# A change to a kernel

A Trainium2 kernel in raw Bass. Each change is traced through the code before it is run; then its result is given, and at the end why.

## The inputs

From the reference program:

~~~python
kernel_name = 'mk_flamingo_gated_d4_seqx_r4_de1ee5'
~~~

The reference program's inputs, by name, type and shape:

~~~text
x: float32 [8, 256, 256]
ctx_1024: float32 [8, 256, 256]
mask_Bx1xSxS2_ik1: int32 [8, 1, 256, 256]
g_xattn: float32 [4]
g_ffn: float32 [4]
L0_ffn_routing_token: float32 [256]
L0_ffn_light_gamma: float32 [256]
L0_ffn_light_w1: float32 [256, 128]
L0_ffn_light_b1: float32 [128]
L0_ffn_light_w2: float32 [128, 256]
L0_ffn_light_b2: float32 [256]
L0_ffn_heavy_gamma: float32 [256]
L0_ffn_heavy_w1: float32 [256, 1024]
L0_ffn_heavy_b1: float32 [1024]
L0_ffn_heavy_w2: float32 [1024, 256]
L0_ffn_heavy_b2: float32 [256]
L1_xattn_Wq: float32 [256, 256]
L1_xattn_bq: float32 [256]
L1_xattn_Wk: float32 [256, 256]
L1_xattn_bk: float32 [256]
L1_xattn_Wv: float32 [256, 256]
L1_xattn_bv: float32 [256]
L1_xattn_Wo: float32 [256, 256]
L1_xattn_bo: float32 [256]
L1_ffn_Wr: float32 [256, 8]
L1_ffn_W1: float32 [8, 256, 1024]
L1_ffn_b1: float32 [8, 1024]
L1_ffn_W2: float32 [8, 1024, 256]
L1_ffn_b2: float32 [8, 256]
L2_xattn_W_q: float32 [256, 256]
L2_xattn_W_k: float32 [256, 256]
L2_xattn_W_v: float32 [256, 256]
L2_xattn_W_o: float32 [256, 256]
L2_xattn_b_o: float32 [256]
L2_ffn_norm_weight: float32 [256]
L2_ffn_gate_w: float32 [8, 256]
L2_ffn_w1: float32 [8, 512, 256]
L2_ffn_b1: float32 [8, 512]
L2_ffn_w2: float32 [8, 256, 512]
L2_ffn_b2: float32 [8, 256]
L3_xattn_Wq: float32 [256, 256]
L3_xattn_bq: float32 [256]
L3_xattn_Wkv: float32 [256, 512]
L3_xattn_bkv: float32 [512]
L3_xattn_Wo: float32 [256, 256]
L3_xattn_bo: float32 [256]
L3_ffn_w1: float32 [1024, 256]
L3_ffn_conv_w: float32 [1024, 1, 3]
L3_ffn_conv_b: float32 [1024]
L3_ffn_w2: float32 [256, 1024]
~~~

## The kernel

This version passes the check below. Parts that the changes do not touch are left out, as marked.

~~~python
from contextlib import ExitStack
import numpy as np
import concourse.bass as bass
from concourse import mybir
F32 = mybir.dt.float32
F32R = mybir.dt.float32r
BF16 = mybir.dt.bfloat16
I32 = mybir.dt.int32
U32 = mybir.dt.uint32
ALU = mybir.AluOpType
ACT = mybir.ActivationFunctionType
AX = mybir.AxisListType
ds = bass.ds
P = 128
B, S, D = 8, 256, 256
HEADS, DH = 16, 16
T = B * S
TILES = T // P
KC = D // P
GROUPS = T // 512
# ... lines 21 to 23 left out
LAYERS = 4
EXPERTS = 8
# ... lines 26 to 35 left out
NJ = {0: 9, 1: 8, 2: 4}
NT = 2 * T // P + EXPERTS - 1
# ... lines 38 to 40 left out
FED = {0: T // P, 1: 2 * T // P, 2: 2 * T // P, 3: T // P}
AHEAD = 8
LATE = (AHEAD, AHEAD + 5, T // P + AHEAD, 2 * T // P + 2, NT)
# ... lines 44 to 50 stand in the diff
OUT = {0: B, 1: B, 2: B, 3: B}
Q3P = 12
V_STEPS = (0, 6, 13, 17)
# ... lines 54 to 64 left out
    at = 0
# ... lines 66 to 72 left out
def build(nc, io, upto=8):
    ctx = ExitStack()
    with ctx:
        def sb(name, shape, dt=F32, stack=ctx):
            return stack.enter_context(nc.sbuf_tensor(name, shape, dt))
        def sem(name, n=None):
            if n is None:
                return ctx.enter_context(nc.semaphore(name))
            return [ctx.enter_context(nc.semaphore(f"{name}{i}")) for i in range(n)]
        x_res = sb("x_res", [P, TILES, D])
        wide = sb("wide", [P, KC * T])
# ... lines 84 to 100 left out
        gt = sb("gt", [P, 16, TILES])
        eq = sb("eq", [P, 2, TILES, 8])
        picked = sb("picked", [P, TILES, 8], BF16)
        ones_b = sb("ones_b", [P, P], BF16)
        tri_b = sb("tri_b", [P, P], BF16)
# ... lines 106 to 112 stand in the diff
        gone = sb("gone", [P, 2])
# ... lines 114 to 120 stand in the diff
        wslots = wslot[:].rearrange("p s n -> p (s n)")
        def col(name, i=0, parts=P):
            return cols[0:parts, COLS[name][0] + i:COLS[name][0] + i + 1]
        at = ExitStack()
# ... lines 125 to 166 left out
        fs = ExitStack()
# ... lines 168 to 172 left out
        xg = sb("xg", [P, 2, D], F32, fs)
        xh = sb("xh", [P, 2, KC, P], F32R, fs)
        xl = sb("xl", [P, 2, KC, P], F32R, fs)
        hn = sb("hn", [P, 8 * P], F32, fs)
        hh = sb("hh", [P, 8, P], F32R, fs)
        hl = sb("hl", [P, 8, P], F32R, fs)
        bb = sb("bb", [P, 3 * BIAS], F32, fs)
        tile_of = sb("tile_of", [P, 2, TILES], F32, fs)
# ... lines 181 to 186 stand in the diff
        def tile_in(i, p):
            if isinstance(i, int) and 2 <= i < AHEAD:
                return wide[:, T - (AHEAD - i) * D:T - (AHEAD - i - 1) * D]
            return xg[:, p]
        def landed(l, n):
            first, last = LATE[1] - LATE[0], LATE[4] - LATE[3]
            if n == 0:
                return late_in[0], 16 * ((first + last) * (l - 1) + first)
            if n == 3:
                return late_in[0], 16 * (first + last) * l
            return late_in[n], 16 * (LATE[n + 1] - LATE[n]) * l
        def home(i):
# ... lines 199 to 204 stand in the diff
                         for r in range(3))
        def place(e):
# ... lines 207 to 216 left out
        yg = wslots.rearrange("p (r d) -> p r d", d=D)
# ... lines 218 to 221 left out
        size = wide[:].rearrange("p (c t) -> p c t", t=512)
        def probs_at(t, h):
            return probs[:, 2 * (t % 2) + h, :] if t % 4 < 2 else probs2[:, 2 * (t % 2) + h, :]
        def biases(l, e):
# ... lines 226 to 233 stand in the diff
        x_in = sem("x_in", GROUPS)
        consts = sem("consts")
# ... lines 236 to 240 left out
        wproj_in, ctx_in = sem("wproj_in"), sem("ctx_in", GROUPS)
# ... lines 242 to 256 left out
        route_v = [None] + sem("route_v", 2)
# ... lines 258 to 261 left out
        y_mm, y_done = {0: sem("y0_mm"), 3: sem("y3_mm")}, sem("y_done", LAYERS)
        bias_in, pos_mm, placed, tables = sem("bias_in"), sem("pos_mm"), sem("placed"), sem("tables")
        pre_done, split_hi, split_done, late_in = sem("pre_done"), sem("split_hi"), sem("split_done"), sem("late_in", 3)
        xt_out, hot_done, idx_mm, idx_done, xq_in = sem("xt_out"), sem("hot_done"), sem("idx_mm"), sem("idx_done"), sem("xq_in", 2 + (AHEAD - 2) // 2)
# ... lines 266 to 272 stand in the diff
        diag_done, cv_mm = sem("diag_done"), sem("cv_mm")
        amx_mm, hrow_mm, q3_rows = sem("amx_mm"), sem("hrow_mm"), sem("q3_rows")
# ... lines 275 to 298 left out
            return parts[n][:, DH * r:DH * r + DH].rearrange("h d c t -> (d c) h t")[:, :, g * 512:(g + 1) * 512]
        def hid_bank(p):
# ... lines 301 to 308 stand in the diff
            if u in (3, 5, 7) and g >= 2:
                return (xn2f if u == 7 else xn2)[:, g - 2]
            return xng[:, g % 2]
        block = ctx.enter_context(nc.Block())
        @block.sync
        def _(sp):
            def load_ctx(g):
                sp.dma_start(ctx_at(g), io["ctxT"][:, g * 512:(g + 1) * 512].rearrange("(c p) t -> p c t", p=P)
                             ).then_inc(ctx_in[g], 16)
            for g in range(GROUPS):
                sp.dma_start(x_res[:, 4 * g:4 * g + 4, :],
                             io["x"][g * 512:(g + 1) * 512, :].rearrange("(t p) d -> p t d", p=P)).then_inc(x_in[g], 16)
                if g == 0:
                    sp.dma_start(ident[:], io["ident"]).then_inc(const_in, 16)
                    sp.dma_start(cols[:], io["cols"]).then_inc(const_in, 16)
                load_ctx(g)
            def store_k(l, g):
                sp.wait_ge(khi_done, GROUPS * l + g + 1)
                sp.wait_ge(klo_done, GROUPS * l + g + 1)
                for r, part in enumerate((k_hi(g), k_lo(g))):
                    sp.dma_start(rows_of(1, r, g), part.bitcast(F32)).then_inc(k_out[g % 2], 16)
            def store_q(l, g):
                sp.wait_ge(qhi_done, GROUPS * l + g + 1)
                sp.wait_ge(qlo_done, GROUPS * l + g + 1)
# ... lines 333 to 339 stand in the diff
                             io["W2_3"].rearrange("(j p) d -> p j d", p=P)).then_inc(w0_in, 16)
            def load_proj(l):
                sp.wait_ge(xo_done[l - 1], B)
                sp.dma_start(wproj[:], io[f"wproj_{l}"].rearrange("w (c p) n -> p w c n", p=P)
                             ).then_inc(wproj_in, 16)
                sp.dma_start(bob[:], io[f"bo_{l}"]).then_inc(wproj_in, 16)
            for l in lo_l:
                if l in (1, 2):
                    if l == 2:
                        sp.wait_ge(lg_mm, GROUPS + 1)
                    sp.dma_start(wg[:], io[f"wg_{l}"].rearrange("(c p) e -> p c e", p=P)).then_inc(wg_in, 16)
# ... lines 351 to 358 left out
                if l == 0:
                    def load_v(g):
                        sp.dma_start(v_in[:, 4 * g:4 * g + 4, :],
                                     io["ctx"][g * 512:(g + 1) * 512, :].rearrange("(t p) d -> p t d", p=P)).then_inc(x_in[g], 16)
# ... lines 363 to 389 left out
                if l == 0:
                    w1 = wslots[:, 0:KC * NJ[0] * P].rearrange("p (c h) -> p c h", c=KC)
                    w2 = wslots[:, KC * NJ[0] * P:W0].rearrange("p (j d) -> p j d", d=D)
                    for k, n in enumerate(W0_STEPS):
# ... lines 394 to 398 left out
                        if k < 4:
                            h = slice(k % 2 * W0 // 8, (k % 2 + 1) * W0 // 8)
                            sp.dma_start(w1[:, k // 2, h], io["W1_0"][k // 2 * P:(k // 2 + 1) * P, h]).then_inc(w0_in, 16)
                        else:
                            j = 3 * (k - 4)
                            sp.dma_start(w2[:, j:j + 3, :],
                                         io["W2_0"][j * P:(j + 3) * P, :].rearrange("(j p) d -> p j d", p=P)).then_inc(w0b_in, 16)
                if not ffn(l):
                    continue
                if l == 0:
                    sp.wait_ge(xo_done[0], B)
                    sp.dma_start(b2b[:], io["b2_0"]).then_inc(later_in, 16)
# ... lines 411 to 445 stand in the diff
                    sp.dma_start(io["out"].rearrange("(t p) d -> p t d", p=P)[:, 4 * g:4 * g + 4, :],
                                 x_res[:, 4 * g:4 * g + 4, :]).then_inc(out_done, 16)
                sp.wait_ge(out_done, 16 * GROUPS)
            else:
# ... lines 450 to 453 left out
                sp.dma_start(io["out"].rearrange("(t p) d -> p t d", p=P), x_res[:]).then_inc(out_done, 16)
                sp.wait_ge(out_done, 16)
        @block.gpsimd
        def _(pool):
# ... lines 458 to 470 left out
            def load_stack(l, b, at):
# ... lines 472 to 477 left out
                if at == 0 and b < SLOTS:
                    nc.gpsimd.dma_start(stack[MAXROW:MAXROW + 65:64, b % SLOTS, 1].rearrange("p c n -> p (c n)"),
                                        io["ones_rows"]).then_inc(stack_in[b % SLOTS], 16)
                pool.wait_ge(*stored((q_out, k_out)[of], l, b // 2))
                rows = lambda r, n: stack[64 * h + DH * r:64 * h + DH * (r + n), b % SLOTS, of]
                part = parts[of, h][:, :, b * S:(b + 1) * S]
                first, both = (0, 1) if of else (2, 0)
                nc.gpsimd.dma_start(rows(first, 1), part[0:DH]).then_inc(stack_in[b % SLOTS], 16)
                nc.gpsimd.dma_start(rows(both, 2), part).then_inc(stack_in[b % SLOTS], 16)
# ... lines 487 to 490 left out
            def add_bo(l, b):
# ... lines 492 to 495 left out
                nc.gpsimd.tensor_tensor(x, x, bob[:].unsqueeze(1).broadcast_to([P, 2, D]), ALU.add).then_inc(bias_added, 1)
            def scale_w1(c):
# ... lines 498 to 500 left out
                nc.gpsimd.tensor_scalar(w1[:, c, 0:P], w1[:, c, 0:P], col("gamma_l", c), None, ALU.mult).then_inc(w0_scaled, 1)
                nc.gpsimd.tensor_scalar(w1[:, c, P:], w1[:, c, P:], col("gamma_h", c), None, ALU.mult).then_inc(w0_scaled, 1)
# ... lines 503 to 514 left out
            for l in lo_l:
# ... lines 516 to 518 left out
                if l in (1, 2) and ffn(l):
# ... lines 520 to 522 left out
                    else:
                        pool.wait_ge(y_done[1], FED[1])
# ... lines 525 to 567 left out
                if l == 0 and ffn(0):
                    for q in range(W0_CUTS):
                        lows(1, q)
                    pool.wait_ge(later_in, 64)
# ... lines 572 to 582 left out
                if l in (1, 2) and ffn(l):
                    n = 2 * KC * NJ[l] * P
                    def load_biases(e):
                        nc.gpsimd.dma_start(biases(l, e), io[f"b_{l}"][e * P:(e + 1) * P, :]).then_inc(bias_in, 16)
                    def split(e):
                        slot, late, pieces = e % 2, range(LATE[e - 1], LATE[e]) if e < 5 else (), 2 * CUTS
                        def gather_some(piece):
                            for i in late[piece * len(late) // pieces:(piece + 1) * len(late) // pieces]:
                                gather(i, home(i)).then_inc(late_in[(e - 1) % 3], 16)
                        if e == 4:
                            pool.wait_ge(*landed(l, 0))
                        for q in range(CUTS):
# ... lines 595 to 598 left out
                            nc.gpsimd.tensor_tensor(wh, w, zero[:].broadcast_to([P, n // CUTS]), ALU.add).then_inc(split_hi, 1)
# ... lines 600 to 607 left out
                    def fetch(e):
                        if e == 2:
                            pool.wait_ge(split_done, EXPERTS * (l - 1) + 2)
                        else:
                            pool.wait_ge(tiles_done, pool.value_load(upto_e[0:1, e - 3:e - 2], min_val=1, max_val=2 * NT + 2))
# ... lines 613 to 635 left out
                    pool.wait_ge(idx_done, 2 * l - 1)
                    for i in range(AHEAD):
                        gather(i, tile_in(i, i % 2)).then_inc(xq_in[i if i < 2 else 1 + i // 2], 16)
                    pool.wait_ge(idx_done, 2 * l)
# ... lines 640 to 643 left out
                    for i in range(LATE[0], LATE[1]):
                        gather(i, home(i)).then_inc(late_in[0], 16)
                    for e in range(2, EXPERTS):
                        if e > 2:
# ... lines 648 to 662 stand in the diff
            def transposes(u, g):
                if u in HALVES:
# ... lines 665 to 678 left out
            def keys_values(l, g):
                p = g % 2
                pe.wait_ge(ctx_in[g], 16 * (l + 1))
# ... lines 682 to 699 left out
            def queries(l, g):
                pe.wait_ge(xT_done, GROUPS * (2 * l - 1) + g + 1)
                if l == 1 and g + 1 < GROUPS:
                    transposes(2 * l, g + 1)
                at = q_bank(l, g)
                if at == 4:
                    pe.wait_ge(v_done, GROUPS * (l + 1))
                if g:
                    same = [n for n in range(g) if q_bank(l, n) == at]
                    if same:
                        pe.wait_ge(qlo_done, GROUPS * l + same[-1] + 1)
                for oc in range(KC):
                    for kc in range(KC):
                        mm = pe.matmul(PS[:, at + oc, :], wproj[:, 0, kc, oc * P:(oc + 1) * P],
                                       xnT[:, kc, ds(g * 512, 512)], start=(kc == 0), stop=(kc == KC - 1))
                mm.then_inc(q_mm, 1)
# ... lines 716 to 877 left out
            def to_tokens(l, g):
                pe.wait_ge(lg_done, GROUPS * (l - 1) + g + 1)
                if g == 1:
                    pe.wait_ge(route_v[l], 3)
# ... lines 882 to 900 left out
            def outputs(n, j):
# ... lines 902 to 908 left out
                if j == 0 and n >= 2:
                    pe.wait_ge(y_done[0], 4 * n - 4)
# ... lines 911 to 930 left out
            def sparse(l):
                nj = NJ[l]
                nh = nj // 4
                n0, h0 = NT * (l - 1), NT * (NJ[1] // 4) * (l - 1)
# ... lines 935 to 938 left out
                def a(i, p, turn):
# ... lines 940 to 944 left out
                    else:
                        n = ((NT + 1) // 2 if p == 0 else NT // 2) - AHEAD // 2
                        pe.wait_ge(xg_in[p], 16 * (n * (l - 1) + turn - AHEAD // 2))
                    if not (isinstance(i, int) and n0 + i == 0):
                        pe.wait_ge(xl_done, n0 + i)
# ... lines 950 to 952 left out
                def b(i, q, off):
                    p = q % 2
                    pe.wait_ge(xl_done, n0 + i + 1)
# ... lines 956 to 964 left out
                def d(i):
                    for h in range(nh):
                        pe.wait_ge(gelu_done, h0 + nh * i + h + 1)
                        if not (isinstance(i, int) and n0 + i == 0):
                            pe.wait_ge(hl_done, h0 + nh * i - nh + h + 1 if not (isinstance(i, int) and i == 0) else h0)
# ... lines 970 to 973 left out
                def e(i, q, off):
                    pe.wait_ge(hl_done, h0 + nh * i + nh)
                    pe.wait_ge(e_done, n0 + i + 1)
                    o = PS[:, 5, 0:D]
                    add = lambda x, w: pe.matmul(o, x, w, start=False, stop=True, skip_group_check=True)
                    for j in range(nj):
                        w = ds(off + (KC * nj * P + j * D), D)
                        add(hh[:, j, :], hi[:, w])
                        add(hl[:, j, :], hi[:, w])
                        mm = add(hh[:, j, :], lo[:, w])
                    mm.then_inc(tiles_done, 1)
                pe.wait_ge(route_v[l], ROUTE + 3)
                pe.wait_ge(bias_added, GROUPS)
                every = picked[:].rearrange("p t e -> p (t e)")
                pe.matmul(PS[:, 6, P:2 * P], ones_b[:], every, start=True, stop=True).then_inc(tiles_done, 1)
# ... lines 989 to 1003 left out
                pe.wait_ge(hot_done, 2 * l)
                for j in range(2 * TILES):
# ... lines 1006 to 1012 stand in the diff
                                       xh[:, 0].rearrange("p c t -> p (c t)"), start=(half == 0), stop=True,
                                       skip_group_check=True)
                mm.then_inc(pos_mm, 1)
                def turn(i):
                    d(i - 1)
                    if i < NT:
# ... lines 1019 to 1029 left out
            def quantised():
# ... lines 1031 to 1056 left out
                def output(g):
                    for h in range(2):
                        pe.wait_ge(n2_done, 2 * g + h + 1)
                        if g:
                            pe.wait_ge(y_done[3], 4 * g - 2 + 2 * h)
# ... lines 1062 to 1133 left out
        def _(act):
# ... lines 1135 to 1184 left out
            def queries(l, g):
                act.wait_ge(q_mm, GROUPS * (l - 1) + g + 1)
                act.wait_ge(*stored(q_out, l, g - 2))
                for oc in range(KC):
                    ins = nc.scalar.activation(q_hi(g)[:, oc], PS[:, q_bank(l, g) + oc, :], ACT.Identity,
                                               bias=col(f"bq{l}", oc) if l != 2 else 0.0)
                ins.then_inc(qhi_done, 1)
# ... lines 1192 to 1345 left out
            def sparse(l):
                nh = NJ[l] // 4
                n0, h0 = NT * (l - 1), NT * (NJ[1] // 4) * (l - 1)
# ... lines 1349 to 1388 left out
                def turn(i):
# ... lines 1390 to 1498 left out
        def _(dve):
            nc.vector.memset(nm[:], 0.0).then_inc(consts, 1)
            nc.vector.memset(ones[:], 1.0).then_inc(consts, 1)
            def stats(u, t):
                nc.vector.bn_stats(st6[:, t, :], x_res[:, t, :]).then_inc(ln_s, 1)
# ... lines 1504 to 1506 left out
            def group_variances(u, g):
                dve.wait_ge(ln_s, TILES * u + 4 * g + 4)
                for t in range(4 * g, 4 * g + 4):
                    ins = nc.vector.bn_aggr(mv[:, t, :], st6[:, t, :])
                ins.then_inc(ln_v[u], 1)
                dve.wait_ge(ln_v[u], 8 * g + 1)
                nc.vector.tensor_scalar(sml[:, 0, 4 * g:4 * g + 4], mv[:, 4 * g:4 * g + 4, 1], LN_EPS, None, ALU.add
                                        ).then_inc(ln_v[u], 1)
            def group_scales(u, g):
                q = lambda n: sml[:, n, 4 * g:4 * g + 4]
                k = 8 * g + 2
                def then(ins):
                    nonlocal k
                    k += 1
                    ins.then_inc(ln_v[u], 1)
                    dve.wait_ge(ln_v[u], k)
                dve.wait_ge(ln_a, roots_before(u) + g + 1)
                then(nc.vector.reciprocal(q(2), q(1)))
                then(nc.vector.tensor_tensor(q(3), q(2), q(2), ALU.mult))
                then(nc.vector.tensor_tensor(q(4), q(3), q(0), ALU.mult))
                then(nc.vector.tensor_scalar(q(5), q(4), -0.5, 1.5, ALU.mult, ALU.add))
                then(nc.vector.tensor_tensor(q(8), q(2), q(5), ALU.mult))
                then(nc.vector.scalar_tensor_tensor(q(9), mv[:, 4 * g:4 * g + 4, 0], -1.0, q(8), ALU.mult, ALU.mult))
# ... lines 1530 to 1545 left out
                def then(ins):
                    nonlocal k
                    k += 1
                    ins.then_inc(ln_v[u], 1)
                    dve.wait_ge(ln_v[u], k)
# ... lines 1551 to 1573 left out
                def then(ins):
                    nonlocal k
                    k += 1
                    ins.then_inc(ln_v[1], 1)
                    dve.wait_ge(ln_v[1], k)
# ... lines 1579 to 1594 left out
                def then(ins):
                    nonlocal k
                    k += 1
                    ins.then_inc(ln_v[u], 1)
                    dve.wait_ge(ln_v[u], k)
# ... lines 1600 to 1635 left out
                def then(ins):
                    nonlocal k
                    k += 1
                    ins.then_inc(ln_x, 1)
                    dve.wait_ge(ln_x, k)
# ... lines 1641 to 1657 left out
            def keys_low(l, g):
                dve.wait_ge(khi_done, GROUPS * l + g + 1)
                dve.wait_ge(*stored(k_out, l, g - 2))
                for oc in range(KC):
                    ins = nc.vector.scalar_tensor_tensor(
                        k_lo(g)[:, oc], PS[:, 2 + oc, :], col(f"bk{l}", oc) if l != 2 else 0.0,
                        k_hi(g)[:, oc].bitcast(F32), ALU.add, ALU.subtract)
                ins.then_inc(klo_done, 1)
            def queries(l, g):
                dve.wait_ge(qhi_done, GROUPS * l + g + 1)
                if l or g >= 2:
                    dve.wait_ge(*stored(q_out, l, g - 2))
                if l == 0:
                    nc.vector.tensor_tensor(q_lo(g), PS[:, 2 * g:2 * g + 2, :], q_hi(g).bitcast(F32), ALU.subtract
                                            ).then_inc(qlo_done, 1)
                    return
                for oc in range(KC):
                    ins = nc.vector.scalar_tensor_tensor(
                        q_lo(g)[:, oc], PS[:, q_bank(l, g) + oc, :], col(f"bq{l}", oc) if l != 2 else 0.0,
                        q_hi(g)[:, oc].bitcast(F32), ALU.add, ALU.subtract)
                ins.then_inc(qlo_done, 1)
# ... lines 1679 to 1769 left out
            def centre(l):
                dve.wait_ge(lg_mm, (GROUPS + 1) * (l - 1) + 1)
                for kc in range(KC):
                    ins = nc.vector.scalar_tensor_tensor(wg[:, kc, :], PS[:, 7, 0:EXPERTS], -1.0 / D, wg[:, kc, :], ALU.mult, ALU.add)
                    if l == 1 or kc == KC - 1:
                        ins.then_inc(route_v[l], 1)
            def add_out(l, more):
                if l == 2 and ffn(l):
# ... lines 1778 to 1780 left out
                    ins.then_inc(route_v[l], 1)
# ... lines 1782 to 1812 left out
            def ternary():
                w1f, w2f = wslot[:, 0, 0:2048], wslot[:, 1, 0:2048]
                ts = nc.vector.tensor_scalar
# ... lines 1816 to 1841 left out
            def stats_out0(b):
                dve.wait_ge(xo_done[0], b + 1)
                for t in range(2):
                    nc.vector.bn_stats(st6[:, ds(2 * b + t, 1), :].rearrange("p t n -> p (t n)"),
                                       x_res[:, ds(2 * b + t, 1), :].rearrange("p t d -> p (t d)")).then_inc(ln_s, 1)
# ... lines 1847 to 1853 left out
            def route(l):
                k = 2
                def then(ins):
                    nonlocal k
                    k = k + 1
                    ins.then_inc(route_v[l], 1)
                    dve.wait_ge(route_v[l], k)
                for g in range(GROUPS):
# ... lines 1862 to 1866 left out
                    ts = range(4 * g, 4 * g + 4)
                    then(nc.vector.tensor_copy(lgs[:, 4 * g:4 * g + 4].rearrange("p t e -> p (t e)"), PS[:, logits_bank(g), 0:32]))
                    for t in ts:
                        ins = nc.vector.max(mx8[:, t, :], lgs[:, t, :])
                    then(ins)
                    for t in ts:
                        ins = nc.vector.max_index(ix8[:, t, :], mx8[:, t, :], lgs[:, t, :])
                    then(ins)
                then(nc.vector.tensor_copy(gt[:, 0:2, :], ix8[:, :, 0:2].rearrange("p t k -> p k t")))
# ... lines 1876 to 1881 stand in the diff
                    nonlocal k
                    k += 1
                    ins.then_inc(route_v[l], 1)
                    dve.wait_ge(route_v[l], k)
                tt, ts = nc.vector.tensor_tensor, nc.vector.tensor_scalar
                if l == 1:
                    dve.wait_ge(later_in, 64)
                for m in range(2):
                    nc.vector.tensor_tensor(eq[:, m], iotas[:, 0:8].unsqueeze(1).broadcast_to([P, TILES, 8]),
                                            gt[:, m, :].unsqueeze(2).broadcast_to([P, TILES, 8]), ALU.is_equal
                                            ).then_inc(route_v[l], 1)
                k += 2
                dve.wait_ge(route_v[l], k)
                then(tt(picked[:], eq[:, 0], eq[:, 1], ALU.add))
                assert k == ROUTE + 3
                total, where = scan[:, 0, 0, :], scan[:, 1]
                dve.wait_ge(tiles_done, (NT + 1) * (l - 1) + 1)
# ... lines 1899 to 1904 left out
                for step in (1, 2, 4):
                    nc.vector.tensor_copy(escan[:, 1 - es, 0:step], escan[:, es, 0:step])
                    then(tt(escan[:, 1 - es, step:], escan[:, es, step:], escan[:, es, 0:8 - step], ALU.add))
                    es = 1 - es
                upto = escan[:, es, :]
                then(tt(escan[:, 2, :], upto, escan[:, 3, :], ALU.subtract))
                then(ts(escan[:, 2, :], escan[:, 2, :], float(P), None, ALU.mult))
                dve.wait_ge(pos_mm, 2 * l - 1)
                then(tt(where, PS[:, 7, 0:P].rearrange("p (t e) -> p t e", e=8),
                        escan[:, 2, :].unsqueeze(1).broadcast_to([P, TILES, 8]), ALU.add))
# ... lines 1915 to 1921 stand in the diff
                then(ts(tile_of[:], tile_of[:], MAGIC, -MAGIC, ALU.add, ALU.add))
                then(nc.vector.scalar_tensor_tensor(row_of[:], tile_of[:], -float(P), posf[:], ALU.mult, ALU.add))
                in_tile = eq[:].rearrange("p m t e -> p (m t) e")[:, :, 0:AHEAD]
                tt(in_tile, iotas[:, 0:AHEAD].unsqueeze(1).broadcast_to([P, n, AHEAD]),
                   join(tile_of[:]).unsqueeze(2).broadcast_to([P, n, AHEAD]), ALU.is_equal)
                then(tt(in_row[:], iotas[:].unsqueeze(1).broadcast_to([P, n, P]),
                        join(row_of[:]).unsqueeze(2).broadcast_to([P, n, P]), ALU.is_equal))
# ... lines 1929 to 1935 stand in the diff
                then(ts(gt[:, 4, :], gt[:, 3, :], 1.0, None, ALU.add))
                then(nc.vector.reciprocal(gt[:, 5, :], gt[:, 4, :]))
# ... lines 1938 to 1946 stand in the diff
                    else:
                        then(nc.vector.scalar_tensor_tensor(tile_e[:, e % 2, :], iotas[:, 0:NT], escan[:, es, e:e + 1],
                                                            tile_e[:, 1 - e % 2, :], ALU.is_ge, ALU.add))
                of, third, spot = tile_e[:, 0, :], tile_e[:, 1, :], tile_e[:, 2, :]
                then(ts(of, tile_e[:, 1, :], float(EXPERTS - 1), None, ALU.min))
                then(ts(third, of, 1.0 / 3.0, MAGIC, ALU.mult, ALU.add))
                then(ts(third, third, -MAGIC, -3.0, ALU.add, ALU.mult))
# ... lines 1954 to 1957 left out
                ts(upto_e[:], upto[0:1], 1.0 + (NT + 1) * (l - 1), None, ALU.add).then_inc(tables, 1)
# ... lines 1959 to 1961 left out
            def plan_late(l):
                k, n = PLANNED, 2 * TILES
                def then(ins):
                    nonlocal k
                    k += 1
                    ins.then_inc(route_v[l], 1)
                    dve.wait_ge(route_v[l], k)
                tt, ts = nc.vector.tensor_tensor, nc.vector.tensor_scalar
# ... lines 1970 to 1982 stand in the diff
                t0 = (NT + 1) * (l - 1) + 1
                def a(i, p):
                    dve.wait_ge(xh_done, n0 + i + 1)
# ... lines 1986 to 1992 left out
                def pre(i):
                    off = dve.value_load(table[0:1, 2, ds(i, 1)], min_val=0, max_val=2 * BIAS)
                    if not (isinstance(i, int) and n0 + i == 0):
                        dve.wait_ge(yo_done, n0 + i)
                    nc.vector.tensor_copy(PS[:, 5, 0:D], bb[:, ds(off, D)]).then_inc(e_done, 1)
                def d(i):
                    for h in range(nh):
                        dve.wait_ge(hh_done, h0 + nh * i + h + 1)
                        at = slice(4 * h, 4 * h + 4)
# ... lines 2002 to 2013 stand in the diff
                pre(0)
                plan_late(l)
                for q in range(CUTS):
                    split_low(l, 1, q)
                a(1, 1)
                def turn(i):
# ... lines 2020 to 2026 stand in the diff
                    turn(i)
# ... lines 2028 to 2054 stand in the diff
                queries(l + 1, 2)
                queries(l + 1, 3)
            def feed():
# ... lines 2058 to 2074 left out
            def feed_stats(n):
                dve.wait_ge(y_done[0], 4 * n + 4)
                for t in range(4):
                    stats(2, 4 * n + t)
            def add_feed(n):
                dve.wait_ge(y_mm[0], NJ[0] * (n + 1))
                dve.wait_ge(bias_added, n + 1)
                for t in range(4):
                    x = x_res[:, 4 * n + t, :]
                    nc.vector.scalar_tensor_tensor(x, PS[:, 2 * (n % 2) + t // 2, (t % 2) * D:(t % 2 + 1) * D], tg[:, 4:5], x,
                                                   ALU.mult, ALU.add).then_inc(y_done[0], 1)
            def quantised():
# ... lines 2087 to 2114 left out
                def then(ins):
                    nonlocal k
                    k += 1
                    ins.then_inc(q3_p, 1)
                    dve.wait_ge(q3_p, k)
                def add(g):
                    for t in range(4):
# ... lines 2122 to 2124 left out
                        nc.vector.scalar_tensor_tensor(x, PS[:, t // 2, (t % 2) * D:(t % 2 + 1) * D], q3g[:, g % 2, 1, t:t + 1],
                                                       x, ALU.mult, ALU.add).then_inc(y_done[3], 1)
# ... lines 2127 to 2199 left out
def layout(a):
# ... lines 2201 to 2215 left out
        np.arange(P, dtype=np.float32).reshape(P, 1),
    ]
    ctx = a["ctx_1024"].reshape(T, D)
# ... lines 2219 to 2241 left out
def kernel(**inputs):
# ... lines 2243 to 2246 left out
    io = {name: nc.dram_tensor(name + "_dram", a.shape, mybir.dt.from_np(a.dtype), kind="ExternalInput").ap()
          for name, a in arrays.items()}
    io["out"] = nc.dram_tensor("out_dram", (T, D), F32, kind="ExternalOutput").ap()
# ... lines 2250 to 2252 left out
~~~

## The check

Each version is built for the chip and then run in the instruction-level simulator with its race detector on. The run must end, and the outputs must be finite and agree with the reference within bounds. A version can fail by a data race, a semaphore race, a deadlock, NaN or inf, wrong values, a read of memory that it has not written, or a refusal by the build. The simulator fills memory that was never written with NaN and refuses most reads of bytes that still belong to an earlier tile.

## Change 1, to the kernel above

~~~diff
--- before.py
+++ after.py
@@ -44,7 +44,7 @@
 CUTS = 4
 SPLITS = CUTS * EXPERTS
 ROUTE = 17
-PLANNED = 56
+PLANNED = 59
 BY_GROUP = (0, 4, 6)
 HALVES = (3, 5)
 HALF = {3: 7, 5: 9}
@@ -106,7 +106,6 @@
         scan = sb("scan", [P, 2, TILES, 8])
         escan = sb("escan", [P, 4, 8])
         posf = sb("posf", [P, 2, TILES])
-        pos = sb("pos", [P, 2, TILES], U32)
         tile_e = sb("tile_e", [P, 3, NT])
         table = sb("table", [1, 3, NT], I32)
         upto_e = sb("upto_e", [1, 8], I32)
@@ -114,7 +113,6 @@
         iotas = sb("iotas", [P, P])
         tri = sb("tri", [P, P])
         zero = sb("zero", [P, 1])
-        yo = sb("yo", [P, 2, D])
         q3 = sb("q3", [P, 8])
         ws = ExitStack()
         wslot = sb("wslot", [P, 2, 4096], F32, ws)
@@ -181,6 +179,7 @@
         row_of = sb("row_of", [P, 2, TILES], F32, fs)
         ids = sb("ids", [P, 2 * TILES, 2 * AHEAD], BF16, fs)
         idx = sb("idx", [P, NT], U32, fs)
+        into = sb("into", [P, NT], U32, fs)
         late = sb("late", [P, NT - 4 * AHEAD, D], F32, fs)
         fs.close()
         in_row = wide[:, 2048:4096].bitcast(BF16).rearrange("p (j n) -> p j n", n=P)
@@ -199,6 +198,8 @@
             flat = lambda x: x.rearrange("p a t d -> p (a t d)")
             where = (wide[:, 2048:4096], flat(xng[:]), flat(xn2[:]), late[:].rearrange("p i d -> p (i d)"))[i // AHEAD - 1]
             return where[:, i % AHEAD * D:(i % AHEAD + 1) * D]
+        def result(i):
+            return wide[:, i * D:(i + 1) * D] if i < 2 * AHEAD else home(i)
         rest = NT - AHEAD
         ids_late = hn[:].bitcast(BF16)[:, 0:4 * TILES * rest].rearrange("p (j n) -> p j n", n=2 * rest)
         lgs, mx8, ix8 = (hn[:, r * P:(r + 1) * P].bitcast(F32 if r < 2 else U32).rearrange("p (t e) -> p t e", e=8)
@@ -226,8 +227,8 @@
             return bb[:, place(e) * BIAS:place(e) * BIAS + D + NJ[l] * P]
         def ctx_at(g):
             return xnT[:, :, g * 512:(g + 1) * 512]
-        xt = nc.dram_tensor("x_tokens", (T, D), F32, kind="Internal").ap()
-        ys = nc.dram_tensor("ys_sorted", (NT * P, D), F32, kind="Internal").ap()
+        xt = nc.dram_tensor("x_tokens", (P + T, D), F32, kind="Internal").ap()
+        yt = nc.dram_tensor("y_tokens", (P + 2 * T, D), F32, kind="Internal").ap()
         parts = nc.dram_tensor("qk_parts", (2, 2, 2 * DH, PAIRS, T), F32, kind="Internal").ap()
         PS = ctx.enter_context(nc.psum_tensor("PS", [P, 8, 512], F32))
         const_in, later_in = sem("const_in"), sem("later_in")
@@ -266,7 +267,7 @@
         xg_in, xg_mm, xh_done, xl_done = sem("xg_in", 2), sem("xg_mm"), sem("xh_done"), sem("xl_done")
         e_done, hid_mm, gelu_done = sem("e_done"), sem("hid_mm"), sem("gelu_done")
         ht_mm, hh_done, hl_done = sem("ht_mm"), sem("hh_done"), sem("hl_done")
-        tiles_done, yo_done, ys_out, yg_in = sem("tiles_done"), sem("yo_done"), sem("ys_out", 2), sem("yg_in", 8)
+        tiles_done, yo_done, yt_out, yg_in = sem("tiles_done"), sem("yo_done"), sem("yt_out", 2), sem("yg_in", 2 * GROUPS)
         bias_scaled, bias_added = sem("bias_scaled"), sem("bias_added")
         q3_mm, q3_v, q3_p = sem("q3_mm"), sem("q3_v"), sem("q3_p")
         row_mm, bc_done, tap_done, cv_v, cv_done = sem("row_mm"), sem("bc_done"), sem("tap_done"), sem("cv_v"), sem("cv_done")
@@ -301,8 +302,6 @@
             return 6 if p else 1
         def fed(l):
             return (yo_done, NT * l) if l in (1, 2) else (y_done[l], FED[l])
-        def added(k):
-            return k // 4 * 4 + (1, 3, 2, 4)[k % 4]
         def xn_slot(u, g):
             if u == 1 and g < 2:
                 return xn0[:, g]
@@ -333,7 +332,7 @@
                 for r, part in enumerate((q_hi(g), q_lo(g))):
                     sp.dma_start(rows_of(0, r, g), part.bitcast(F32)).then_inc(q_out[g % 2], 16)
             def load_ternary():
-                sp.wait_ge(y_done[2], 24)
+                sp.wait_ge(y_done[2], 16)
                 sp.dma_start(wslot[:, 0, 0:2048].rearrange("p (c h) -> p c h", c=KC),
                              io["W1_3"].rearrange("(c p) h -> p c h", p=P)).then_inc(w0_in, 16)
                 sp.dma_start(wslot[:, 1, 0:2048].rearrange("p (j d) -> p j d", d=D),
@@ -411,35 +410,32 @@
                     for g in range(GROUPS):
                         load_ctx(g)
                     load_proj(1)
-                    sp.dma_start(ys[2 * T:], io["ctx"][0:NT * P - 2 * T, :]).then_inc(later_in, 16)
+                    sp.dma_start(xt[0:P], io["ctx"][0:P, :]).then_inc(later_in, 16)
                     sp.dma_start(tri[:], io["tri"]).then_inc(later_in, 16)
                     sp.dma_start(iotas[:], io["iotas"]).then_inc(later_in, 16)
                 if l in (1, 2):
                     sp.wait_ge(xo_done[l], B)
                     for g in range(GROUPS):
                         sp.wait_ge(xn_ready, GROUPS * (2 * l + 1) + g + 1)
-                        sp.dma_start(xt[g * 512:(g + 1) * 512, :].rearrange("(t p) d -> p t d", p=P), xn_slot(2 * l + 1, g)
+                        sp.dma_start(xt[P + g * 512:P + (g + 1) * 512, :].rearrange("(t p) d -> p t d", p=P), xn_slot(2 * l + 1, g)
                                      ).then_inc(xt_out, 16)
                     n0 = NT * (l - 1)
                     def load_tile(i, p):
                         sp.wait_ge(xg_mm, n0 + i - AHEAD + 1 if i < AHEAD + 2 else n0 + i - 1)
                         sp.dma_start(xg[:, p], home(i)).then_inc(xg_in[p], 16)
-                    def store_tile(i, p):
-                        sp.wait_ge(yo_done, n0 + i + 1)
-                        sp.dma_start(ys[P * i:P * (i + 1), :], yo[:, p]).then_inc(ys_out[p], 16)
-                    for i in range(AHEAD - 3):
-                        store_tile(i, i % 2)
                     for i in range(AHEAD, NT):
                         if i in LATE:
                             n = LATE.index(i)
                             sp.wait_ge(*landed(l, n))
                         load_tile(i, i % 2)
-                        if 0 <= i - 2 * AHEAD - 2 < GROUPS:
-                            load_ctx(i - 2 * AHEAD - 2)
-                        store_tile(i - 3, (i - 3) % 2)
                     load_proj(l + 1)
-                    for i in range(NT - 3, NT):
-                        store_tile(i, i % 2)
+                    for n in range(2):
+                        sp.wait_ge(yt_out[n], 16 * l * (NT - 2 * AHEAD if n else 2 * AHEAD))
+                    for g in range(GROUPS):
+                        for m in range(2):
+                            first = P + m * T + g * 512
+                            sp.dma_start(yg[:, m * TILES + 4 * g:m * TILES + 4 * g + 4, :],
+                                         yt[first:first + 512, :].rearrange("(t p) d -> p t d", p=P)).then_inc(yg_in[2 * g + m], 16)
             if upto == 8:
                 for g in range(GROUPS):
                     sp.wait_ge(y_done[3], 4 * (g + 1))
@@ -648,15 +644,16 @@
                             fetch(e)
                         split(e)
                     pool.wait_ge(split_done, EXPERTS * l)
-                    pool.wait_ge(placed, l)
-                    for p in range(2):
-                        pool.wait_ge(ys_out[p], 16 * ((NT + 1 - p) // 2) * l)
-                    for k in range(FED[l]):
-                        if k >= 8:
-                            pool.wait_ge(y_done[l], added(k - 8))
-                        nc.gpsimd.indirect_dma_start(yg[:, k, :], None, ys,
-                                                     bass.IndirectOffsetOnAxis(pos[:, k % 2, k // 2:k // 2 + 1], 0)
-                                                     ).then_inc(yg_in[k % 8], 16)
+                    pool.wait_ge(placed, 2 * l)
+                    for i in range(NT):
+                        pool.wait_ge(yo_done, NT * (l - 1) + i + 1)
+                        nc.gpsimd.indirect_dma_start(yt, bass.IndirectOffsetOnAxis(into[:, i:i + 1], 0), result(i), None
+                                                     ).then_inc(yt_out[i // (2 * AHEAD) > 0], 16)
+                        if i == 2 * AHEAD + 3:
+                            pool.wait_ge(yt_out[0], 16 * 2 * AHEAD * l)
+                            for g in range(GROUPS):
+                                nc.gpsimd.dma_start(ctx_at(g), io["ctxT"][:, g * 512:(g + 1) * 512].rearrange("(c p) t -> p c t", p=P)
+                                                    ).then_inc(ctx_in[g], 16)
         @block.tensor
         def _(pe):
             pe.wait_ge(const_in, 32)
@@ -1006,7 +1003,7 @@
                     mm = pe.matmul(PS[:, 7, 0:2 * rest], in_row[:, j, :], ids_late[:, j, :], start=(j == 0), stop=(j == 2 * TILES - 1))
                 mm.then_inc(idx_mm, 1)
                 a(1, 1, 1)
-                pe.wait_ge(idx_done, 2 * l)
+                pe.wait_ge(placed, 2 * l)
                 for bank in (6, 7):
                     for half in range(2):
                         mm = pe.matmul(PS[:, bank, half * 256:half * 256 + 256], xh[:, 0, 0, :],
@@ -1876,6 +1873,22 @@
                 then(nc.vector.tensor_tensor(gt[:, 2, :], mx8[:, :, 1], mx8[:, :, 0], ALU.subtract))
                 then(nc.vector.tensor_tensor(gt[:, 2, :], gt[:, 2, :], sml[:, 8 if l == 1 else 11, :], ALU.mult))
                 assert k == ROUTE
+            def rows_of_tiles(l, k, first, part, block):
+                n = part.shape[1]
+                at = slice(first, first + n)
+                tmp = lambda r: scan[:, 0].rearrange("p t e -> p (t e)")[:, 32 * (r + 1):32 * (r + 1) + n]
+                ts, tt = nc.vector.tensor_scalar, nc.vector.tensor_tensor
+                ts(tmp(0), block, TILES + 0.5, -float(T), ALU.is_gt, ALU.mult).then_inc(route_v[l], 1)
+                dve.wait_ge(route_v[l], k + 1)
+                tt(tmp(1), part, tmp(0), ALU.add).then_inc(route_v[l], 1)
+                dve.wait_ge(route_v[l], k + 2)
+                nc.vector.scalar_tensor_tensor(idx[:, at], block, float(P), tmp(1), ALU.mult, ALU.add).then_inc(idx_done, 1)
+                ts(tmp(2), block, 0.5, col("part"), ALU.is_lt, ALU.mult).then_inc(route_v[l], 1)
+                dve.wait_ge(route_v[l], k + 3)
+                tt(tmp(0), part, tmp(2), ALU.add).then_inc(route_v[l], 1)
+                dve.wait_ge(route_v[l], k + 4)
+                nc.vector.scalar_tensor_tensor(into[:, at], block, float(P), tmp(0), ALU.mult, ALU.add).then_inc(placed, 1)
+                return k + 4
             def plan(l):
                 k = ROUTE
                 def then(ins):
@@ -1915,7 +1928,6 @@
                 for m in range(2):
                     then(tt(eq[:, m], eq[:, m], where, ALU.mult))
                     then(nc.vector.tensor_reduce(posf[:, m, :], eq[:, m], AX.X, ALU.add))
-                nc.vector.tensor_copy(pos[:], posf[:]).then_inc(placed, 1)
                 join = lambda ap: ap.rearrange("p m t -> p (m t)")
                 n = 2 * TILES
                 then(ts(tile_of[:], posf[:], 1.0 / P, -63.5 / P, ALU.mult, ALU.add))
@@ -1929,7 +1941,7 @@
                 ts(ids[:, :, 0:AHEAD], in_tile, col("part"), None, ALU.mult)
                 for m in range(2):
                     at = slice(m * TILES, (m + 1) * TILES)
-                    ins = tt(ids[:, at, AHEAD:], in_tile[:, at, :], iotas[:, 0:TILES].unsqueeze(2).broadcast_to([P, TILES, AHEAD]),
+                    ins = tt(ids[:, at, AHEAD:], in_tile[:, at, :], iotas[:, 1 + m * TILES:1 + (m + 1) * TILES].unsqueeze(2).broadcast_to([P, TILES, AHEAD]),
                              ALU.mult)
                 ins.then_inc(hot_done, 1)
                 dve.wait_ge(route_e, l)
@@ -1938,9 +1950,7 @@
                 then(ts(gt[:, 6, :], gt[:, 5, :], tg[:, 4 + l:5 + l], None, ALU.mult))
                 then(tt(gt[:, 7, :], gt[:, 6, :], gt[:, 3, :], ALU.mult))
                 dve.wait_ge(idx_mm, 2 * l - 1)
-                then(nc.vector.tensor_copy(late[:, 0, 0:AHEAD], PS[:, 6, 0:AHEAD]))
-                nc.vector.scalar_tensor_tensor(idx[:, 0:AHEAD], PS[:, 6, AHEAD:2 * AHEAD], float(P), late[:, 0, 0:AHEAD],
-                                               ALU.mult, ALU.add).then_inc(idx_done, 1)
+                k = rows_of_tiles(l, k, 0, PS[:, 6, 0:AHEAD], PS[:, 6, AHEAD:2 * AHEAD])
                 for e in range(8):
                     if e == 0:
                         then(ts(tile_e[:, 0, :], iotas[:, 0:NT], escan[:, es, 0:1], None, ALU.is_ge))
@@ -1970,13 +1980,11 @@
                 for m in range(2):
                     at = slice(m * TILES, (m + 1) * TILES)
                     ins = tt(ids_late[:, at, rest:], ids_late[:, at, 0:rest],
-                             iotas[:, 0:TILES].unsqueeze(2).broadcast_to([P, TILES, rest]), ALU.mult)
+                             iotas[:, 1 + m * TILES:1 + (m + 1) * TILES].unsqueeze(2).broadcast_to([P, TILES, rest]), ALU.mult)
                 then(ins)
                 ts(ids_late[:, :, 0:rest], ids_late[:, :, 0:rest], col("part"), None, ALU.mult).then_inc(hot_done, 1)
                 dve.wait_ge(idx_mm, 2 * l)
-                then(nc.vector.tensor_copy(late[:, 0, 0:rest], PS[:, 7, 0:rest]))
-                nc.vector.scalar_tensor_tensor(idx[:, AHEAD:], PS[:, 7, rest:2 * rest], float(P), late[:, 0, 0:rest],
-                                               ALU.mult, ALU.add).then_inc(idx_done, 1)
+                rows_of_tiles(l, k, AHEAD, PS[:, 7, 0:rest], PS[:, 7, rest:2 * rest])
             def sparse(l):
                 nh = NJ[l] // 4
                 n0, h0 = NT * (l - 1), NT * (NJ[1] // 4) * (l - 1)
@@ -2002,12 +2010,9 @@
                         nc.vector.tensor_tensor(hl[:, at].rearrange("p j t -> p (j t)"), PS[:, 3 + h, :],
                                                 hh[:, at].rearrange("p j t -> p (j t)").bitcast(F32), ALU.subtract
                                                 ).then_inc(hl_done, 1)
-                def e(i, p, turn):
+                def e(i):
                     dve.wait_ge(tiles_done, t0 + i + 1)
-                    before = ((NT + 1) // 2 if p == 0 else NT // 2) * (l - 1) + turn - 1
-                    if not (isinstance(turn, int) and before == 0):
-                        dve.wait_ge(ys_out[p], 16 * before)
-                    nc.vector.tensor_copy(yo[:, p], PS[:, 5, 0:D]).then_inc(yo_done, 1)
+                    nc.vector.tensor_copy(result(i), PS[:, 5, 0:D]).then_inc(yo_done, 1)
                 dve.wait_ge(tables, l)
                 dve.wait_ge(bias_in, 16 * (EXPERTS * (l - 1) + 2))
                 a(0, 0)
@@ -2020,7 +2025,7 @@
                     d(i - 1)
                     if i + 1 < NT:
                         a(i + 1, (i + 1) % 2)
-                    e(i - 1, (i - 1) % 2, (i - 1) // 2 + 1)
+                    e(i - 1)
                     if i < NT:
                         pre(i)
                 for i in range(1, NT + 1):
@@ -2028,27 +2033,24 @@
                 keys_low(l + 1, 0)
                 if l == 2:
                     dve.wait_ge(ln_x, 1)
-                for t in range(0, TILES, 2):
-                    for n in range(4):
-                        at, k = t + n % 2, 2 * (t + n % 2) + n // 2
-                        dve.wait_ge(yg_in[k % 8], 16 * (FED[l] // 8 * (l - 1) + k // 8 + 1))
-                        if n >= 2:
-                            dve.wait_ge(y_done[l], 2 * t + n - 1)
-                        nc.vector.scalar_tensor_tensor(x_res[:, at, :], yg[:, k, :], gt[:, 6 + n // 2, at:at + 1], x_res[:, at, :],
-                                                       ALU.mult, ALU.add).then_inc(y_done[l], 1)
-                    if t % 4:
-                        g = t // 4
-                        stats(2 * l + 2, t - 2)
-                        stats(2 * l + 2, t - 1)
-                        dve.wait_ge(y_done[l], 2 * t + 4)
-                        stats(2 * l + 2, t)
-                        stats(2 * l + 2, t + 1)
-                        group_variances(2 * l + 2, g)
-                        if g + 1 < GROUPS:
-                            keys_low(l + 1, g + 1)
-                        else:
-                            queries(l + 1, 0)
-                        group_scales(2 * l + 2, g)
+                for g in range(GROUPS):
+                    for m in range(2):
+                        dve.wait_ge(yg_in[2 * g + m], 16 * l)
+                        for t in range(4):
+                            at = 4 * g + t
+                            if m:
+                                dve.wait_ge(y_done[l], 8 * g + t + 1)
+                            nc.vector.scalar_tensor_tensor(x_res[:, at, :], yg[:, m * TILES + at, :], gt[:, 6 + m, at:at + 1],
+                                                           x_res[:, at, :], ALU.mult, ALU.add).then_inc(y_done[l], 1)
+                    for t in range(4):
+                        dve.wait_ge(y_done[l], 8 * g + t + 5)
+                        stats(2 * l + 2, 4 * g + t)
+                    group_variances(2 * l + 2, g)
+                    if g + 1 < GROUPS:
+                        keys_low(l + 1, g + 1)
+                    else:
+                        queries(l + 1, 0)
+                    group_scales(2 * l + 2, g)
                 queries(l + 1, 1)
                 if l == 2 and ffn(3):
                     ternary_sums()
~~~

### Trace

1. Hunks in diff order.
- PLANNED goes from 56 to 59.
- `pos` and `yo` are removed. `into` [P, NT] U32 is added in stack `fs`, ahead of `late`.
- `result(i)` is added: `wide` for i < 16, `home(i)` beyond.
- `ys` becomes `yt` (P + 2T rows), and `xt` grows by P rows.
- `ys_out` becomes `yt_out` (2 semaphores), and `yg_in` stays at 8. `added` is removed.
- `load_ternary` waits for 16 instead of 24.
- SP: 128 rows of `ctx` fill `xt[0:P]`, `xt` stores shift by P, `store_tile` and `load_ctx` leave, and plain `yg` loads come in.
- Pool: gathers become scatters into `yt`, with the ctx loads after scatter 19.
- PE waits `placed` 2l instead of `idx_done` 2l.
- DVE: `rows_of_tiles` is added, block ids become 1..32, `e(i)` writes `result(i)`, and the add loop runs by group.

2. Constants: T = 2048, TILES = 16, NT = 39, AHEAD = 8, rest = 31. In `plan`, one `then` (the copy) is replaced by four `route_v` increments, and `return k + 4` carries them. That is 56 + 3 = 59, matching PLANNED. The idx and into writes raise `idx_done` and `placed` instead, so they do not disturb k.

3. Are the scratch columns legal? `tmp(r)` starts at 32(r+1), so with n = 31 the last is 96..126 of the 128 in `scan[:, 0]`. `total` is columns 0..7. `tmp(0)` is rewritten after the wait for k+3, and its reader was waited for at k+2. Each instruction has one PSUM tensor, `part` or `block`, beside an SBUF tensor, so the PSUM page's one-input rule for VectorE holds.

4. Index arithmetic. For block 1, `idx` = 128 + part, the first shifted row of `xt`. For block 17, the test against 16.5 adds -2048, giving 128 + part again. For block 32 it is 2048 + part, below 2176. An empty slot has block 0 and part 0, so it reads `xt[0]`, filled by the `ctx` load. `later_in` still receives four DMAs, and the Pool's wait for 64 holds. All values are exact in fp32, and ids up to 127 are exact in bf16.

5. `into` for block b is 128b + part, so it spans 128..4223 of 4224 rows. SP reads `first = P + m*T + g*512`: 128 for g=0, m=0 and 3712 through 4223 for the last. For empty slots it is 0 + 0 + p, because `tmp(2)` is `col("part")` where block < 0.5. Rows inside one scatter are distinct, which satisfies the DMA page's rule about repeated indices.

6. Does PE overwrite banks 6 or 7 under a reader? `placed` reaches 2l only after the last read of bank 7. The first call's bank 6 reads precede it on DVE. The new wait covers the extra read that `idx_done` no longer covers.

7. Result slots. Tile 0 is `wide[0:256]`, tile 7 is 1792..2047 (the same place as `tile_in(7)`), and tile 15 is 3840..4095, equal to `home(15)`. Tile 20 is in `xng`, and tile 38 is `late[6]` of 7. Each input was consumed before `tiles_done` for its tile, which `e(i)` waits for. No slot is reused within a layer, so dropping the `ys_out` wait opens nothing there.

8. Could the ctx load hit unscattered results? `ctx_at` covers columns of `xnT`, whose definition is left out. The Pool waits `yt_out[0]` at 16*16*l = 256l, all of scatters 0..15, before loading. If `xnT` lies over `wide`, this closes it. Scatters 16..19 come from `xng`.

9. Semaphore totals: 16 scatters on `yt_out[0]` and 23 on `yt_out[1]` per layer. SP waits 256l and 368l, the full sums. Layer 2 scatters follow `yg_in`, the adds and attention, so no later increment can meet the layer 1 waits. `yg_in[2g+m]` gets 16 per layer and is waited at 16l.

10. Is `wslots` free when `yg` arrives? The Pool passes `split_done` EXPERTS*l before its first scatter, and SP needs all scatters, so the staging reads have ended. `load_ternary` writes yg rows 0..7 and 16..23, which are groups 0 and 1 for both m. Their adds end at y_done = 16. The changed constant agrees.

11. Adds: for g=3, t=3, m=1 the wait is 24+3+1 = 28, the count after the m=0 add. The stats wait is 24+3+5 = 32. Statistics keep their order and count.

12. Deadlock: scatters begin after the last split, while `e(i)` no longer waits for any store. DVE reaches `yg_in` after `yo_done` 39l. PE keys need ctx loads that depend only on `yo_done` and scatters. No cycle appears.

13. Results in `late` stay live after `yo_done` = 39l, while `fed(l)` still reports that value, and `keys_low(l + 1, 0)` runs before the scatters are known to be finished. Where `k_hi` and `k_lo` lie is left out, so this stays undecided.

14. What orders one scatter against the next in `yt`? The loop waits `yo_done` for tile i and issues the DMA. Apart from the single wait at i = 19, no completion is waited for between scatters. Slots total 39*128 = 4992 and real rows 4096, so 896 empty slots land on rows 0..127. On average seven scatters write each dummy row, so different DMAs must write the same DRAM bytes. Example: any two tiles whose partition 127 is empty both write row 127.

15. Does the shared Pool queue order them? The Trainium skill's DMA page says that DMAs on the same engine or queue are not ordered by it, and that a completion semaphore is needed. The wait for `yt_out[0]` at i = 19 separates scatters 0..15 from 20..38, but leaves each set unordered inside. The last 23 scatters alone hold many of the empty slots. The rows are never read, so values are unharmed, yet the writes overlap.

16. Arithmetic, counts and slot reuse agree. The standing fault is the unordered overlapping writes to rows 0..127 of `yt`, forced by counting on any routing. The possible overlap of `late` with key buffers ranks below it. The forecast is a data race, with doubt about whether the detector follows scattered rows that nobody reads.

Verdict before the run: it fails with a data race (chance of passing: 44 in 100).

### Result

The version failed with a data race.

~~~text
RaceCondition: Single-core race (core 0)
WRITE(y_tokens) without proper synchronization with prior op WRITE(y_tokens) that updates yt_out0 to 96, but this WRITE only waited on yt_out0 >= 0. Both are SDMA packets (numbered per (queue, engine) ring, over the whole run, in the order their producers registered them): prior is packet #268 on SWDGE queue 0 (qPoolDynamic) engine 8; current is packet #274 on SWDGE queue 0 (qPoolDynamic) engine 8: same ring (engine 8), but no packet from #268 up to (not including) #274 carries DMB or WB, and a bit on the later packet itself orders nothing before it. Remedy: DMB or WB on the earlier packet (or [cut]
Prior Instruction I-1199 :  PL DMACopy out=[dt.float32@y_tokens_set:[[256, 4224], [1, 256]]] in=[dt.float32@wide_set+1280:[[4096, 128], [1, 256]], dt.uint32@into_set+5:[[39, 128], [1, 1]], R[Pool_last_index_1197]] queue=qPoolDynamic mode=Copy oob_is_err=True cce_op=AluOpType.bypass single_packet=False ant_dge_precooked=False  update:S[yt_out0]+=16
Current Instruction I-1223 :  PL DMACopy out=[dt.float32@y_tokens_set:[[256, 4224], [1, 256]]] in=[dt.float32@wide_set+2816:[[4096, 128], [1, 256]], dt.uint32@into_set+11:[[39, 128], [1, 1]], R[Pool_last_index_1221]] queue=qPoolDynamic mode=Copy oob_is_err=True cce_op=AluOpType.bypass single_packet=False ant_dge_precooked=False  update:S[yt_out0]+=16
~~~

## Trying a fix

Steps 14 and 15 found it. The prior packet #268 belongs to scatter 5 (`into_set+5`, `yt_out0` to 96), the current #274 to scatter 11 (`into_set+11`, waiting only for 0). Both send empty slots to dummy rows. Each tile needs its own 128 dummy rows, without serialising scatters.

~~~diff
--- before.py
+++ after.py
@@ -229,5 +229,5 @@
             return xnT[:, :, g * 512:(g + 1) * 512]
         xt = nc.dram_tensor("x_tokens", (P + T, D), F32, kind="Internal").ap()
-        yt = nc.dram_tensor("y_tokens", (P + 2 * T, D), F32, kind="Internal").ap()
+        yt = nc.dram_tensor("y_tokens", (P + 2 * T + NT * P, D), F32, kind="Internal").ap()
         parts = nc.dram_tensor("qk_parts", (2, 2, 2 * DH, PAIRS, T), F32, kind="Internal").ap()
         PS = ctx.enter_context(nc.psum_tensor("PS", [P, 8, 512], F32))
@@ -1879,4 +1879,6 @@
                 tmp = lambda r: scan[:, 0].rearrange("p t e -> p (t e)")[:, 32 * (r + 1):32 * (r + 1) + n]
                 ts, tt = nc.vector.tensor_scalar, nc.vector.tensor_tensor
+                spare = iotas[:, 1 + 2 * TILES + first:1 + 2 * TILES + first + n]
+                ts(tmp(2), spare, float(P), col("part"), ALU.mult, ALU.add)
                 ts(tmp(0), block, TILES + 0.5, -float(T), ALU.is_gt, ALU.mult).then_inc(route_v[l], 1)
                 dve.wait_ge(route_v[l], k + 1)
@@ -1884,5 +1886,5 @@
                 dve.wait_ge(route_v[l], k + 2)
                 nc.vector.scalar_tensor_tensor(idx[:, at], block, float(P), tmp(1), ALU.mult, ALU.add).then_inc(idx_done, 1)
-                ts(tmp(2), block, 0.5, col("part"), ALU.is_lt, ALU.mult).then_inc(route_v[l], 1)
+                nc.vector.scalar_tensor_tensor(tmp(2), block, 0.5, tmp(2), ALU.is_lt, ALU.mult).then_inc(route_v[l], 1)
                 dve.wait_ge(route_v[l], k + 3)
                 tt(tmp(0), part, tmp(2), ALU.add).then_inc(route_v[l], 1)
~~~

An empty slot of tile i on partition p now writes row 128 * (33 + i) + p, from 4224 to 9215 of 9216, so no two scatters share a row. The `route_v` count and `PLANNED` stay, and the new write to `tmp(2)` precedes a counted DVE instruction. The values are exact in fp32. The main doubt is step 13: results in `late` may lie under key buffers, a race that the first fault could have hidden. Chance of passing: 66 in 100.

The patched version stopped with an error in the simulator.

~~~text
RuntimeError: Attempt to update semaphore #124 ctx_in0 in software dma but it must start at 0 and instead its value is 32
~~~

### A second try, on top of the first

The first fault is gone: the run no longer stops at `y_tokens`, and another fault that it hid now shows. SP raises `ctx_in[0]` by 16 in the first `load_ctx(g)` and by 16 again in the reload at `l == 0`, which gives the message's 32. Change 1 then lets Pool raise the same semaphore, through `nc.gpsimd.dma_start(ctx_at(g), ...)` at `i == 2 * AHEAD + 3`. A software DMA requires its semaphore to be 0 at its first use. The repair has to return these increments to SP and still keep results in `wide` safe. SP already waits for both `yt_out` totals, so `load_ctx` goes there and `keys_values` keeps its counts. Among the other printed DMAs no semaphore is shared by Pool and SP: `yg_in` is now raised by SP alone.

~~~diff
--- before.py
+++ after.py
@@ -433,4 +433,6 @@
                         sp.wait_ge(yt_out[n], 16 * l * (NT - 2 * AHEAD if n else 2 * AHEAD))
                     for g in range(GROUPS):
+                        load_ctx(g)
+                    for g in range(GROUPS):
                         for m in range(2):
                             first = P + m * T + g * 512
@@ -650,9 +652,4 @@
                         nc.gpsimd.indirect_dma_start(yt, bass.IndirectOffsetOnAxis(into[:, i:i + 1], 0), result(i), None
                                                      ).then_inc(yt_out[i // (2 * AHEAD) > 0], 16)
-                        if i == 2 * AHEAD + 3:
-                            pool.wait_ge(yt_out[0], 16 * 2 * AHEAD * l)
-                            for g in range(GROUPS):
-                                nc.gpsimd.dma_start(ctx_at(g), io["ctxT"][:, g * 512:(g + 1) * 512].rearrange("(c p) t -> p c t", p=P)
-                                                    ).then_inc(ctx_in[g], 16)
         @block.tensor
         def _(pe):
~~~

SP alone now raises `ctx_in`: 16 and 32 before the first sparse layer, then 48 and 64, the counts of `16 * (l + 1)`. The loads follow all 39 scatters, so keys of layer l + 1 cannot overwrite `late` early, which also closes step 13. No cycle arises, since scatters need only `yo_done` and the tables. Left-out readers of `ctx_in` or of the reused buffers remain the risk. Chance of passing: 77 in 100.

The patched version passed the check.

The pass, in the simulator and not on a chip, confirms both repairs together; the `ctx_in` hunks were not tested alone. The repairs cure both faults, but the loads wait for `yt_out[1]` too, giving up their overlap with scatters 20..38. "has to return these increments to SP" is false: a separate semaphore for Pool would do. "scatters need only" omits `pool.wait_ge(split_done, EXPERTS * l)`. Closing step 13 rests on left-out lines.

## Why change 1 failed

The DMA page of the Trainium skill decides the first case: one engine or queue does not order two DMAs' writes, and is no substitute for a wait on the completion semaphore. Before the change, `store_tile` gave each result tile its own 128 rows of `ys`, and the `pos` gathers only read them.

The second fault is one of ownership. The same page asks that a DMA semaphore be dedicated and be 0 at its first DMA use, and the simulator holds a software DMA to this. Before the change, SP issued every printed `load_ctx`, so no software DMA was seen to raise `ctx_in`.

On a chip the lost writes fall in rows 0..127, while the loads start at `P + m * T + g * 512`, at least 128. For this race the code therefore shows no wrong output: only the checker objects.

The trace in hindsight. The forecast was right, and by the true cause. Steps 14 and 15 decided it. The result settles step 16's doubt whether the detector reports these unread rows; that it follows actual rows is supported by the first try, which got past the race by separate dummy rows and no wait between scatters.

The trace missed the second fault. Step 8 asked whether the ctx load could overwrite results, and step 12 whether it could deadlock, but neither asked which engine had already raised `ctx_in`.

Step 13's doubt about `late` stays unsettled: the patched version also moved the ctx loads behind all scatters, so its pass does not show whether the earlier order was safe. Step 8 also rested on the unseen `xnT`, and nothing printed here settles it.

To carry over. When gathers become scatters, check where the padding slots write: several indirect DMAs aimed at one shared dummy region overlap unless a completion wait separates them or each gets rows of its own, even if nobody reads them. When a DMA moves to Pool, check that its semaphore is still 0 when a Pool DMA first uses it; an earlier increment by another engine's DMA breaks this.
